# A change to a kernel

A Trainium2 kernel in raw Bass. Each change is traced through the code before it is run; then its result is given, and at the end why.

## The inputs

The reference program's inputs, by name, type and shape:

~~~text
L0_attn_x: float32 [2, 1024, 128]
L0_attn_ln1_g: float32 [128]
L0_attn_ln1_b: float32 [128]
L0_attn_ln2_g: float32 [128]
L0_attn_ln2_b: float32 [128]
L0_attn_W1: float32 [256, 128]
L0_attn_b1: float32 [256]
L0_attn_W2: float32 [128, 256]
L0_attn_b2: float32 [128]
L0_attn_in_proj_w: float32 [512, 128]
L0_attn_conv_w: float32 [256, 1, 4]
L0_attn_conv_b: float32 [256]
L0_attn_x_proj_w: float32 [96, 256]
L0_attn_dt_proj_w: float32 [256, 64]
L0_attn_dt_proj_b: float32 [256]
L0_attn_A_log: float32 [256, 16]
L0_attn_D_param: float32 [256]
L0_attn_out_proj_w: float32 [128, 256]
L0_ffn_gate_w: float32 [128, 8]
L0_ffn_gate_b: float32 [8]
L0_ffn_w1: float32 [8, 128, 128]
L0_ffn_b1: float32 [8, 128]
L0_ffn_w2: float32 [8, 128, 128]
L0_ffn_b2: float32 [8, 128]
L0_ffn_w3: float32 [8, 128, 128]
L0_ffn_b3: float32 [8, 128]
L1_attn_Wq: float32 [128, 128]
L1_attn_Wk: float32 [128, 128]
L1_attn_Wv: float32 [128, 128]
L1_attn_Wr: float32 [128, 128]
L1_ffn_router_w: float32 [8, 128]
L1_ffn_w13: float32 [8, 128, 512]
L1_ffn_w2: float32 [8, 256, 128]
L2_attn_W_in: float32 [4384, 128]
L2_attn_b_in: float32 [4384]
L2_attn_conv_w: float32 [2304, 4]
L2_attn_dt_bias: float32 [32]
L2_attn_A_log: float32 [32]
L2_attn_D: float32 [32]
L2_attn_norm_w: float32 [2048]
L2_attn_W_out: float32 [128, 2048]
L2_attn_b_out: float32 [128]
L2_ffn_gate_W: float32 [128, 8]
L2_ffn_W1: float32 [8, 128, 64]
L2_ffn_b1: float32 [8, 64]
L2_ffn_W2: float32 [8, 64, 128]
L2_ffn_b2: float32 [8, 128]
L2_ffn_Ws1: float32 [128, 64]
L2_ffn_bs1: float32 [64]
L2_ffn_Ws2: float32 [64, 128]
L2_ffn_bs2: float32 [128]
L2_ffn_route_scale: float32 []
L3_attn_W: float32 [128, 384]
L3_attn_b: float32 [384]
L3_ffn_W1: float32 [128, 512]
L3_ffn_b1: float32 [512]
L3_ffn_W2: float32 [512, 128]
L3_ffn_b2: float32 [128]
~~~

## The kernel

This version passes the check below. Parts that the changes do not touch are left out, as marked.

~~~python
from contextlib import ExitStack
import concourse.bass as bass
from concourse import mybir
ALU = mybir.AluOpType
ACT = mybir.ActivationFunctionType
AX = mybir.AxisListType
F32 = mybir.dt.float32
BF16 = mybir.dt.bfloat16
RMAX = bass.bass_isa.ReduceOp.max
P = 128
BATCH, SEQ = 2, 1024
T = BATCH * SEQ
BL = 512
NB = T // BL
NT = T // P
# ... lines 16 to 18 left out
E = 8
DI, DS, DR, DC = 256, 16, 64, 4
MI = DI // P
QB = 128.0
GROUPS = 4
GL = SEQ // GROUPS
I1 = 256
H2, P2, N2 = 32, 64, 128
INTER = H2 * P2
CT = INTER // P
HE = 64
# ... lines 30 to 36 stand in the diff
    ("b_q", 1), ("b_k", 1), ("b_v", 1), ("c1", F3 // P), ("c2", 1),
]
VCOL = {}
# ... lines 40 to 43 left out
TILE_W = [("gate", P), ("h", P), ("out", P), ("gate_bias", 1), ("h_bias", 1), ("taps", DC), ("norm_w", 1)]
TW = sum(c for _, c in TILE_W)
TCOL = {n: sum(c for _, c in TILE_W[:k]) for k, (n, _) in enumerate(TILE_W)}
# ... lines 47 to 53 stand in the diff
POOLED = [("f1", P, E * P), ("f2", P, E * P), ("f3", P, E * P)]
LATE = [
    ("w_bc", P, 2 * N2), ("ew1", P, E * HE), ("ew2", P, E * HE),
# ... lines 57 to 77 left out
def build(nc, a, out, upto=4):
    ctx = ExitStack()
    with ctx:
# ... lines 81 to 84 left out
        def stages(prefix, each, **engines):
            ns = sems(prefix, each)
            for eng, names in engines.items():
                ns[eng] = ctx.enter_context(nc.semaphore(f"{prefix}_{eng}"))
                at = 0
                for item in names.split():
                    name, count = item.split(":")
                    ns[name] = at
                    at += int(count)
            return ns
        ps = ctx.enter_context(nc.psum_tensor("ps", [P, 8, BL], F32))
        spent = sb("spent", [P, 4 * DI])
        W = {n: sb("w_" + n, [p, c])[:, :] for n, p, c in FIRST if n not in ("in_proj", "w1", "w2")}
# ... lines 98 to 106 left out
        ident = sb("ident", [P, P])
# ... lines 108 to 116 left out
        A = sb("A", [P, MI * DS])
        ssum = sb("ssum", [P, BATCH, SEQ])
        sq, lnv = ssum[:, 0, :].rearrange("p (k t) -> p k t", t=BL), ssum[:, 1, :].rearrange("p (k t) -> p k t", t=BL)
        rs = sb("rs", [P, 2, BL])
        gam = sb("gam", [P, 4, 8])
        rt = sb("rt", [P, NT, 4 * E])
        rw = sb("rw", [P, 6, NT, E])
        rm = sb("rm", [P, 4, NT])
        rwb = sb("rwb", [P, 2, NT, E], BF16)
        rtf = sb("rtf", [4 * E, T])
        rtb = sb("rtb", [4 * E, T], BF16)
        pad = work[:, 11 * T:11 * T + 2 * BATCH * (DC - 1 + SEQ)].rearrange("p (j t) -> p j t", j=2 * BATCH)
        parts = sb("parts", [96, T], BF16)
        part_tmp = sb("part_tmp", [32, 2, BL], BF16)
# ... lines 131 to 139 left out
        wo_t = sb("wo_t", [P, 2, P])
# ... lines 141 to 143 left out
        def V(name, k=0, p=P):
            return vec[0:p, VCOL[name] + k:VCOL[name] + k + 1]
        def blk(t, k):
            return t[:, k * BL:(k + 1) * BL]
# ... lines 148 to 152 left out
        slot = lambda n: work[:, n * T:(n + 1) * T]
# ... lines 154 to 156 left out
        X = slot(0)
        XN = slot(1)
        S = slot(2)
        load = sems("load", "x vec weights pooled late experts row")
        const = sems("const", "fill ready")
# ... lines 162 to 173 stand in the diff
        m2 = stages("m2", pe="dt_mm:1 bc_mm:8 cum:1 tot:1 cumT:1 bt:4 gt:4 rms:4",
                    act="arow:1 dt_soft:1 dec:1 cdec:1 hi_mid:8 neg:4 bc:4 bt_out:4 rstd:4",
                    dve="row:1 dt_biased:1 bc_conv:2 dt:1 adt:1 acum:1 dec_sub:1 parts:4 bc_conv1:2 gt_out:4 s_out:4",
                    each="mid bc_pad bc_tap w_in0 w_in1 h_mm h_pad h_tap g_mm sg conv hc tr hdt hdd rows_const rows0 rows1 arg L sdo_mm sdo st first_state rec M yoff ydiag yd ystar y_sum y sqr ss wo outp first_out")
        f2 = stages("f2", pe="logit:1 picked_T:1 y:4", act="sig:1 y_out:4 g:4", dve="picked:1 x_out:4", each="rt_out h gelu wbc hw")
        m3 = stages("m3", pe="qk:8 v:4", act="qk_out:8 v_out:4", dve="s_out:2", each="s peak e p pT pT_out o o_out")
# ... lines 180 to 185 stand in the diff
        block = ctx.enter_context(nc.Block())
        def norm_pe(pe, r, src, ready=None, ready_at=0, use=None):
            def var(k):
# ... lines 189 to 208 left out
        def norm_dve(dve, own, r, src, dst, gain=None, bias=None):
            def scale(k):
# ... lines 211 to 240 left out
        def top2(dve, own, score, ind):
            cur, eq, t, pick = rw[:, 2], rw[:, 3], rw[:, 4], rw[:, 5]
            bc = lambda m: m.unsqueeze(2).to_broadcast([P, NT, E])
# ... lines 244 to 264 left out
        X1, H0 = slot(6), slot(3)
        gated = [slot(4), slot(5)]
        zgate = [slot(4), slot(5)]
        seqs = lambda n: slots(n, 2).rearrange("p (b t) -> p b t", t=SEQ)
        XS, DL, DX = seqs(7), seqs(9), seqs(11)
# ... lines 270 to 274 left out
        bc_whole = slot(2)[0:2 * DS, :]
        pair = lambda bank: ps[:, bank:bank + 2, :]
        flat_pair = lambda bank: pair(bank).rearrange("p k t -> p (k t)")
# ... lines 278 to 285 stand in the diff
            for k in range(NB):
                pe.wait_ge(norm["out"], NB * 1 + k + 1)
                for m in range(MI):
                    n = MI * k + m
                    if n >= 4:
                        pe.wait_ge(m0["act"], m0["biased"] + n - 3)
                    pe.matmul(ps[:, 4 + n % 4, :], W["w1"][:, m * P:(m + 1) * P], blk(H0, k),
                              start=True, stop=True).then_inc(m0["pe"], 1)
        def l0_down_pe(pe):
            for k in range(NB):
                pe.wait_ge(m0["dve"], m0["gated"] + MI * (k + 1))
                if k >= 2:
                    pe.wait_ge(m0["dve"], m0["x1"] + k - 1)
                for m in range(MI):
                    mm = pe.matmul(ps[:, k % 2, :], W["w2"][:, m * P:(m + 1) * P], blk(gated[m], k),
                                   start=(m == 0), stop=(m == MI - 1))
                mm.then_inc(m0["pe"], 1)
# ... lines 303 to 309 stand in the diff
                    n = 2 * MI * k + m
                    if n >= 4:
# ... lines 312 to 340 stand in the diff
            def add_up(u):
                b, m, n = UNITS[u]
                if n == 0 and u:
                    pe.wait_ge(m0["act"], m0["sum_out"] + MI * b + m)
                pe.wait_ge(m0["state"], u + 1)
                for h in range(2):
# ... lines 347 to 353 stand in the diff
            for u in range(len(UNITS)):
                if u + 1 < len(UNITS):
                    pe.wait_ge(m0["drive"], u + 1)
# ... lines 357 to 370 left out
        def l0_up_act(act):
# ... lines 372 to 376 left out
            for k in range(NB):
                for m in range(MI):
                    act.wait_ge(m0["pe"], m0["up"] + MI * k + m + 1)
                    act.activation(blk(gated[m], k), ps[:, 4 + (MI * k + m) % 4, :], ACT.Identity,
                                   bias=V("b1", m)).then_inc(m0["act"], 1)
        def l0_act(act, own):
            norm_act(act, 2, H0)
            for k in range(NB):
                b, h = divmod(k, NB // BATCH)
# ... lines 386 to 416 stand in the diff
            for u, (b, m, n) in enumerate(UNITS):
                if u >= 1:
                    act.wait_ge(m0["scan"], u)
                act.activation(pair(DABANK), in_halves(DL[:, MI * b + m, :]), ACT.Exp,
                               scale=A[:, m * DS + n:m * DS + n + 1]).then_inc(m0["decay"], 1)
# ... lines 422 to 436 left out
        def l0_clip_dve(dve):
            for k in range(NB):
                for m in range(MI):
                    dve.wait_ge(m0["act"], m0["biased"] + MI * k + m + 1)
                    dve.tensor_scalar(blk(gated[m], k), blk(gated[m], k), 1.0, -1.0, ALU.min, ALU.max).then_inc(m0["dve"], 1)
# ... lines 442 to 451 stand in the diff
            dve.wait_ge(m0["gamma"], 1)
            own(dve.tensor_scalar(g, gam[:, 2, 0:GROUPS], EPS, None, ALU.add))
            own(dve.reciprocal(g, g))
            own(dve.tensor_scalar(g, g, QB, None, ALU.mult))
        def l0_scale_dve(dve, own, k):
            lim = QB - EPS
            for h in range(BL // GL):
                part = X1[:, k * BL + h * GL:k * BL + (h + 1) * GL]
                q = (k * BL // GL + h) % GROUPS
                own(dve.tensor_scalar(part, part, gam[:, 3, q:q + 1], lim, ALU.mult, ALU.min))
            dve.tensor_scalar(blk(X1, k), blk(X1, k), -lim, None, ALU.max).then_inc(m0["dve"], 1)
# ... lines 463 to 505 stand in the diff
                if u >= 4:
                    dve.wait_ge(m0["ysum"], u - 3)
                dve.tensor_tensor(h, DX[:, MI * b + m, :], flat_pair(BMM), ALU.mult).then_inc(m0["drive"], 1)
                dve.wait_ge(m0["drive"], u + 1)
                dve.wait_ge(m0["decay"], u + 1)
                dve.tensor_tensor_scan(h, flat_pair(DABANK), h, 0.0, ALU.mult, ALU.add).then_inc(m0["scan"], 1)
            for j in range(BATCH * MI):
                dve.wait_ge(m0["act"], m0["sum_out"] + j + 1)
# ... lines 514 to 516 left out
            dve.wait_ge(f0["summed"], E * NB)
            dve.tensor_reduce(vsum[:, :], vacc[:, :].rearrange("p (e k) -> p e k", k=NB), AX.X, ALU.add).then_inc(f0["dve"], 1)
# ... lines 519 to 527 stand in the diff
                pool.wait_ge(m0["scan"], u + 1)
                pool.wait_ge(c_in[u % 3], 16 * (u // 3 + 1))
                pool.tensor_tensor(HS[u % 4], HS[u % 4], CB[u % 3], ALU.mult).then_inc(m0["state"], 1)
            f0_weigh_pool(pool, E * NB - 1)
        def picked_pe(pe, g, bank=4):
            pe.wait_ge(g["dve"], g["picked"] + 1)
# ... lines 534 to 539 left out
        def picked_out_dve(dve, g, bank=4):
            dve.wait_ge(g["pe"], g["picked_T"] + 1)
            dve.tensor_copy(rtf[:, :].rearrange("p (k t) -> p k t", t=BL), ps[0:4 * E, bank:bank + 4, :]).then_inc(g["rt_out"], 1)
        lg, pr = slot(11)[0:E, :], slot(12)[0:E, :]
        EX, EY = 2, 3
        r1 = [ssum[:, 0, u * BL:(u + 1) * BL] for u in range(2)]
        r2 = [ssum[:, 1, u * BL:(u + 1) * BL] for u in range(2)]
        r3 = w_t[:, :, :].rearrange("p u c -> p (u c)")[:, 0:BL]
# ... lines 548 to 589 left out
            pool.tensor_tensor(r3, r3, wbc[q % 2], ALU.mult).then_inc(f0["pooled"], 1)
        def f0_pe(pe):
            pe.wait_ge(load["weights"], 16 * len(SOON))
            for k in range(NB):
                pe.wait_ge(norm["out"], NB * 0 + k + 1)
                pe.matmul(ps[0:E, 4 + k, :], W["gate0"][:, :], blk(XN, k), start=True, stop=True).then_inc(f0["pe"], 1)
            pe.wait_ge(f0["act"], f0["lg"] + NB)
            l0_up_pe(pe)
            pe.wait_ge(f0["dve"], f0["probs"] + BATCH)
            for i in range(NT):
                mm = pe.transpose(ps[:, 2, i * E:(i + 1) * E], pr[:, i * P:(i + 1) * P], ident[0:E, 0:E])
# ... lines 601 to 615 stand in the diff
            for k in range(NB):
                act.wait_ge(f0["pe"], f0["logit"] + k + 1)
                act.activation(blk(lg, k), ps[0:E, 4 + k, :], ACT.Identity, bias=V("gate_b", 0, E)).then_inc(f0["act"], 1)
            for b in range(BATCH):
                act.wait_ge(f0["dve"], f0["top"] + b + 1)
# ... lines 621 to 628 stand in the diff
                dve.tensor_reduce(gmx[0:E, b:b + 1], lg[:, b * SEQ:(b + 1) * SEQ], AX.X, ALU.max, negate=True).then_inc(f0["dve"], 1)
            l0_norm_dve(dve, own)
# ... lines 631 to 635 left out
            l0_clip_dve(dve)
            l0_peak_dve(dve, own)
# ... lines 638 to 649 stand in the diff
            act.activation(vT[:, :], ps[0:E, 4, 0:P], ACT.Copy).then_inc(f0["act"], 1)
        def gate_act(act, f):
            for k in range(NB):
                act.wait_ge(f["pe"], f["mix"] + k + 1)
                act.activation(blk(G, k), ps[:, 4 + k, :], ACT.Silu).then_inc(f["act"], 1)
        def gate_block(dve, own, f, s_ready, s_at, k):
            dve.wait_ge(f["act"], f["g"] + k + 1)
            dve.wait_ge(s_ready, s_at + k + 1)
            own(dve.tensor_tensor(blk(S, k), blk(S, k), blk(G, k), ALU.mult))
            dve.tensor_tensor(blk(X, k), blk(X, k), blk(S, k), ALU.add).then_inc(f["dve"], 1)
# ... lines 660 to 669 left out
        NH, LAG, N1 = len(hid), 5, E * NB
        share_bc = [ssum[:, u, h * BL:(h + 1) * BL] for u in range(2) for h in range(2)]
        share_in = [f1["w_in0"], f1["w_in1"], f1["w_in2"], f1["w_in3"]]
        by_expert = rw[:, 0].rearrange("p i e -> p (i e)")
# ... lines 674 to 680 stand in the diff
        OUT = {k: COMB[BATCH - 1] + 1 + k for k in range(NB)}
        soft_buf = lambda j: (QW, PW)[j // NB][:, 4 * (j % NB):4 * (j % NB) + 4, :]
        at_step = lambda plan, n: [j for j, step in plan.items() if step == n]
        def l1_side_pe(pe, n):
            for j in at_step(SOFT, n):
                k, b = j % NB, j % NB // (NB // BATCH)
                if j == NB:
                    pe.wait_ge(m1["dve"], m1["wk_scaled"] + BATCH)
                elif j:
                    pe.wait_ge(m1["weighted"], j)
                for i in range(4):
                    mm = pe.matmul(four(SIDE)[:, i, :], tile(XN, 4 * k + i), W["wq"] if j < NB else wks[:, b, :], start=True, stop=True)
                mm.then_inc(m1["soft_mm"], 1)
            for b in at_step(GQ, n):
                pe.wait_ge(m1["weighted"], NB)
                if b:
                    pe.wait_ge(m1["dve"], m1["wk_scaled"] + b)
                for i in range(TB):
                    mm = pe.matmul(ps[:, SIDE, 0:P], ones_1[:, :], QW[:, b * TB + i, :], start=(i == 0), stop=(i == TB - 1))
                mm.then_inc(m1["pe"], 1)
            for b in at_step(GK, n):
                pe.wait_ge(m1["weighted"], 2 * NB)
                if b:
                    pe.wait_ge(m1["dve"], m1["wv_scaled"] + b)
                for i in range(TB):
                    mm = pe.matmul(ps[:, SIDE, 0:1], PW[:, b * TB + i, :], ones_1[:, 0:1], start=(i == 0), stop=(i == TB - 1))
                mm.then_inc(m1["pe"], 1)
            for b in at_step(COMB, n):
                pe.wait_ge(m1["dve"], m1["wv_scaled"] + BATCH if b == 0 else m1["comb_out"] + b)
                pe.matmul(ps[:, SIDE, 0:P], wvs[:, b, :], W["wr"], start=True, stop=True).then_inc(m1["pe"], 1)
            for k in at_step(OUT, n):
                if k == 0:
                    pe.wait_ge(m1["dve"], m1["comb_out"] + BATCH)
                else:
                    pe.wait_ge(m1["act"], m1["s_out"] + k)
                pe.matmul(ps[:, SIDE, :], wcomb[:, k // (NB // BATCH), :], blk(XN, k), start=True, stop=True).then_inc(m1["pe"], 1)
# ... lines 717 to 723 left out
        def l1_side_dve(dve, own, n):
            bc = lambda v: v.unsqueeze(2).to_broadcast([P, 4, P])
            for j in at_step(SOFT, n - 1):
                peak = stat[:, 0, 0:4]
# ... lines 728 to 763 left out
        def l1_pe(pe):
# ... lines 765 to 787 left out
            def logits(k):
# ... lines 789 to 793 left out
                if k == 2:
                    ups(0)
# ... lines 796 to 803 stand in the diff
                    ups(n)
                if n == 1:
                    pe.wait_ge(f1["dve"], f1["shared"] + 1)
                    pe.transpose(ps[:, TURN_BANK, 0:P], by_expert, ident[:, :]).then_inc(f1["pe"], 1)
# ... lines 808 to 830 left out
        def l1_dve(dve, own):
            bc = lambda v: v.unsqueeze(2).to_broadcast([P, NT, E])
# ... lines 833 to 844 left out
            dve.wait_ge(m1["act"], m1["exps"] + 1)
# ... lines 846 to 850 left out
            chosen_share(dve, own, rw[:, 0], 1e-6)
            dve.tensor_tensor(by_expert.rearrange("p (e i) -> p i e", i=NT), rw[:, 1], bc(rm[:, 2, :]), ALU.mult).then_inc(f1["dve"], 1)
# ... lines 853 to 860 stand in the diff
            own(dve.tensor_tensor(rw[:, 1], score, rt[:, :, 0:E], ALU.mult))
            own(dve.tensor_reduce(rm[:, 2, :], rw[:, 1], AX.X, ALU.add))
# ... lines 863 to 865 left out
        def share(dve, own, score, floor):
            bc = lambda v: v.unsqueeze(2).to_broadcast([P, NT, E])
# ... lines 868 to 904 left out
        def l2_sync(sp):
            def load_tile(n):
                sp.dma_start(w_t[:, n % 2, :], a["tile_w"][:, (n % CT) * TW:(n % CT + 1) * TW]).then_inc((m2["w_in0"], m2["w_in1"])[n % 2], 16)
            def load_rows(n):
                b, t = divmod(n, CT)
                here = slice(b * SEQ, (b + 1) * SEQ)
                for h in range(2):
                    of_head = slice(2 * t + h, 3 * H2, H2)
                    r = ROW0 + 3 * h
                    rows = (m2["rows0"], m2["rows1"])[n % 2]
# ... lines 915 to 1205 left out
        def l2_dve(dve, own):
# ... lines 1207 to 1240 left out
            def convolve(n, u):
                dve.wait_ge(m2["h_tap"], n + 1)
                for tap in range(K3):
                    c = dve.scalar_tensor_tensor(HC[u], HP[:, tap:tap + SEQ], par(u, "taps", tap), HC[u], ALU.mult, ALU.add)
                    if tap < K3 - 1:
                        own(c)
                c.then_inc(m2["conv"], 1)
# ... lines 1248 to 1269 left out
            def recur(n, b, t, k):
# ... lines 1271 to 1275 left out
                for c in range(max(4 * k, 1), halves[k][1]):
                    for h in range(2):
                        cols = slice(h * P2, (h + 1) * P2)
# ... lines 1279 to 1312 left out
            for k in range(NB):
# ... lines 1314 to 1318 left out
                dve.tensor_scalar(blk(S, k), blk(S, k), V("b_out"), None, ALU.add).then_inc(m2["dve"], 1)
        def stairs(pool, own, part):
            u, what = divmod(part, STAIRS // 2)
            w, m = arg_w[:, u, :, :], arg_m[:, u, :, :, :].rearrange("k c h l -> k (c h) l")
            def corner(t, keep, fill):
                edge, step = 2 * PAIRED, 1 if fill == 0.0 else 0
                rows = t.shape[1]
                low, high = t[:, :, 0:edge].rearrange("k c (i j) -> k c i j", j=2), t[:, :, edge:]
# ... lines 1327 to 1333 stand in the diff
            if what == 0:
                pool.memset(w, 1.0)
                own(pool.memset(m, 0.0))
# ... lines 1337 to 1491 left out
        def l3_act(act, own):
# ... lines 1493 to 1500 left out
            for r in range(ROWS + 1):
                if r < ROWS:
# ... lines 1503 to 1506 left out
                    act.activation(prob[r % 2][:, 0:w * P],
                                   ps[:, 2 * (r % 2):2 * (r % 2) + 2, :].rearrange("p k t -> p (k t)")[:, 0:w * P], ACT.Exp,
                                   bias=stat[:, 1, r:r + 1], scale=SC1, accum_out=stat[:, 2, r:r + 1]).then_inc(m3["e"], 1)
                    act.wait_ge(f3["h"], r + 1)
                    act.activation(mid[r // (F3 // P)][r % (F3 // P)], ps[:, H_BANK, :], ACT.Relu,
                                   bias=V("c1", r % (F3 // P))).then_inc(f3["relu"], 1)
# ... lines 1513 to 1530 left out
                    dve.tensor_scalar(stat[:, 1, r:r + 1], stat[:, 0, r:r + 1], -SC1, None, ALU.mult).then_inc(m3["peak"], 1)
# ... lines 1532 to 1537 left out
        def f3_pe(pe):
            M = F3 // P
# ... lines 1540 to 1556 left out
        def _(sp):
            for k in range(NB):
                sp.dma_start(blk(X, k), a["x"][:, k * BL:(k + 1) * BL]).then_inc(load["x"], 16)
# ... lines 1560 to 1562 left out
            for n, _, _ in POOLED:
                sp.dma_start(W[n], a[n]).then_inc(load["pooled"], 16)
            sp.wait_ge(load["weights"], 16 * len(SOON))
# ... lines 1566 to 1580 stand in the diff
                sp.dma_start(CB[u % 3], bc_rows[DS + n:DS + n + 1, b * SEQ:(b + 1) * SEQ].to_broadcast([P, SEQ])).then_inc(c_in[u % 3], 16)
                if u % 2:
                    q = u // 2
                    if q >= 2:
                        sp.wait_ge(f0["pooled"], q - 1)
                    sp.dma_start(wbc[q % 2], w_rows[q // NB:q // NB + 1, (q % NB) * BL:(q % NB + 1) * BL].to_broadcast([P, BL])).then_inc(w_in[q % 2], 16)
            sp.wait_ge(f0["summed"], E * NB)
# ... lines 1588 to 1602 left out
        def _(pool):
# ... lines 1604 to 1628 left out
            for t, w in ((sel2, P2), (sel, P)):
                for k in range(3):
                    ins = pool.affine_select(t[:, :, :], t[:, :, :], [[-1, H2], [0, w]], ALU.not_equal, 1.0,
                                             base=-H2 * k, channel_multiplier=1)
                    if k == 2 and w == P:
# ... lines 1634 to 1640 stand in the diff
                l2_pool(pool, own)
        @block.tensor
# ... lines 1643 to 1694 left out
def layout(inputs):
    import numpy as np
    f = {k: np.asarray(v) for k, v in inputs.items()}
    a0, f0, a1, f1 = ({k.split(p)[1]: v for k, v in f.items() if k.startswith(p)}
# ... lines 1699 to 1701 left out
    cols = lambda v: v.reshape(-1, P).T
    taps = lambda w: w.reshape(-1, P, w.shape[-1]).transpose(1, 0, 2).reshape(P, -1)
    rows = lambda w: w.reshape(-1, P, w.shape[-1]).transpose(1, 0, 2).reshape(P, -1)
    def low(v):
        z = np.zeros((P, 1), np.float32)
        z[:v.size, 0] = v.reshape(-1)
        return z
# ... lines 1709 to 1715 stand in the diff
        eb1=cols(f2["b1"].reshape(-1)), sb1=low(f2["bs1"]), sb2=cols(f2["bs2"]),
        route_scale=np.broadcast_to(f2["route_scale"].reshape(1, 1), (P, 1)),
        b_q=cols(a3["b"][:P]), b_k=cols(a3["b"][P:2 * P]), b_v=cols(a3["b"][2 * P:]),
# ... lines 1719 to 1721 left out
    tile_w = dict(
        gate=by_tile(w_in[:, :INTER]), h=by_tile(w_in[:, INTER:2 * INTER]), out=by_tile(rows(a2["W_out"].T)),
        gate_bias=by_tile(cols(a2["b_in"][:INTER])), h_bias=by_tile(cols(a2["b_in"][INTER:2 * INTER])),
        taps=by_tile(taps(a2["conv_w"][:INTER])), norm_w=by_tile(cols(a2["norm_w"])))
    per_expert = lambda w: w.transpose(1, 0, 2).reshape(w.shape[1], -1)
    out = dict(
        x=f["L0_attn_x"].reshape(T, P).T,
        vec=np.concatenate([vectors[n] for n, _ in VECTORS], axis=1),
# ... lines 1730 to 1736 stand in the diff
        w_bc=w_in[:, 2 * INTER:2 * INTER + 2 * N2], w_dt=w_in[:, 2 * INTER + 2 * N2:],
        gate2=f2["gate_W"], ew1=per_expert(f2["W1"]), ew2=rows(f2["W2"].reshape(E * HE, P)),
        eb2=np.concatenate([np.zeros((E, P), np.float32)] + [f2["b2"]] * 3), sw1=f2["Ws1"], sw2=f2["Ws2"],
# ... lines 1740 to 1752 left out
~~~

## The check

Each version is built for the chip and then run in the instruction-level simulator with its race detector on. The run must end, and the outputs must be finite and agree with the reference within bounds. A version can fail by a data race, a semaphore race, a deadlock, NaN or inf, wrong values, a read of memory that it has not written, or a refusal by the build. The simulator fills memory that was never written with NaN and refuses most reads of bytes that still belong to an earlier tile.

## Change 1, to the kernel above

~~~diff
--- before.py
+++ after.py
@@ -30,7 +30,7 @@
 F3 = 512
 VECTORS = [
     ("ln1_g", 1), ("ln1_b", 1), ("ln2_g", 1), ("ln2_b", 1), ("b1", MI), ("b2", 1),
-    ("conv_w", MI * DC), ("conv_b", MI), ("dt_b", MI), ("a_log", MI * DS), ("d", MI),
+    ("conv_w", MI * DC), ("conv_b", MI), ("a_log", MI * DS), ("d", MI),
     ("gate_b", 1), ("fb1", E), ("fb2", E), ("fb3", E),
     ("bc_bias", 2), ("bc_conv", 2 * DC), ("b_out", 1), ("d2", CT),
     ("eb1", E * HE // P), ("sb1", 1), ("sb2", 1), ("route_scale", 1),
@@ -47,7 +47,7 @@
 SOON = [("gate0", P, E), ("w1", P, DI), ("w2", P, MI * P)]
 FIRST = SOON + [
     ("in_proj", P, 2 * DI), ("x_proj", P, MI * (DR + 2 * DS)),
-    ("dt_proj", DR, DI), ("out_proj", P, MI * P),
+    ("dt_proj", DR + 1, DI), ("out_proj", P, MI * P),
     ("wq", P, P), ("wk", P, P), ("wvT", P, P), ("wr", P, P), ("router", P, E),
     ("w_dt", P, H2), ("gate2", P, E), ("eb2", 4 * E, P), ("sw1", P, HE), ("sw2", HE, P),
 ]
@@ -162,12 +162,12 @@
         act_own, dve_own, pool_own = (ctx.enter_context(nc.semaphore(n)) for n in ("act_own", "dve_own", "pool_own"))
         NORM = "mean centred square var log rstd out"
         norm = sems("norm", NORM)
-        m0 = stages("m0", pe="up:8 down:4 proj:16 xd:8 dtp:8 outp:4",
-                    act="sign:3 biased:8 evac:16 xs:4 xd_out:4 e_ready:8 sum_out:4",
-                    dve="weff:1 gated:8 x1:4 peak:1 scaled:4 conv:4 bc:4 delta:8 dtx:4 ygate:4 s_out:4",
-                    each="gamma b_mm c_out c_rows c_in0 c_in1 c_in2 ysum decay drive scan state")
+        m0 = stages("m0", pe="up:8 down:4 proj:16 outp:4",
+                    act="sign:3 biased:8 evac:16 sum_out:4",
+                    dve="weff:1 gated:8 x1:4 peak:1 scaled:4 ygate:4 s_out:4",
+                    each="gamma xd dtp group_peak dt_ones xs xd_out e_ready conv bc b_lo delta dtx b_mm c_out c_rows c_in0 c_in1 c_in2 ysum decay drive scan state")
         f0 = stages("f0", pe="logit:4 probs_T:1 picked_T:1 vT:1 mix:4", act="lg:4 exps:2 v_out:1 g:4",
-                    dve="top:2 probs:2 probs_out:1 picked:1 v:1 x_out:4", each="rt_out rows w_in0 w_in1 h1 h2 h3 r1 r2 r3 pooled summed")
+                    dve="top:2 probs:2 probs_out:1 picked:1 v:1 x_out:4", each="rt_out rows ind_in w_in0 w_in1 h1 h2 h3 r1 r2 r3 pooled summed")
         m1 = stages("m1", pe="logit:1 gq:2 gk:2 comb:2 s:4", act="exps:1 s_out:4",
                     dve="sub:1 wk_scaled:2 wv_scaled:2 comb_out:2", each="soft_mm less_max exp weighted")
         f1 = stages("f1", pe="shares_T:1", act="g:4", dve="shared:1 x_out:4", each="rt_out rows w_in0 w_in1 w_in2 w_in3 gate silu up h weighed y")
@@ -180,6 +180,7 @@
         f3 = stages("f3", pe="y:4", act="g:4", dve="x_out:4", each="h relu")
         ends = [f0, f1, f2, f3]
         done = sems("done", "stored")
+        ind_rows = nc.dram_tensor("ind_rows", [E, T], F32, kind="Internal").ap()
         w_rows = nc.dram_tensor("w_rows", [E, T], F32, kind="Internal").ap()
         share_rows = nc.dram_tensor("share_rows", [E, T], F32, kind="Internal").ap()
         bc_rows = nc.dram_tensor("bc_rows", [2 * DS, T], F32, kind="Internal").ap()
@@ -278,8 +279,8 @@
         in_halves = lambda t: t.rearrange("p (k t) -> p k t", t=BL)
         UNITS = [(b, m, s) for b in range(BATCH) for m in range(MI) for s in range(DS)]
         tmp4 = slot(13).rearrange("p (k t) -> p k t", t=BL)
-        dt_low = slot(11)[0:DR, :]
-        bc_rest = slot(12)[0:32, :].rearrange("p (k t) -> p k t", t=BL)
+        dt_low = slot(3)[0:DR + 1, :]
+        bc_rest = rs[0:32, :, :]
         def l0_up_pe(pe):
             norm_pe(pe, 1, XN, norm["out"])
             pe.wait_ge(m0["dve"], m0["weff"] + 1)
@@ -303,7 +304,6 @@
         def l0_pe(pe):
             pe.wait_ge(load["weights"], 16 * len(FIRST))
             norm_pe(pe, 2, X1, m0["dve"], m0["scaled"])
-            pe.wait_ge(f0["rt_out"], 1)
             for k in range(NB):
                 pe.wait_ge(norm["out"], NB * 2 + k + 1)
                 for m in range(2 * MI):
@@ -312,29 +312,44 @@
                         pe.wait_ge(m0["act"], m0["evac"] + n - 3)
                     pe.matmul(ps[:, 4 + m, :], W["in_proj"][:, m * P:(m + 1) * P], blk(H0, k),
                               start=True, stop=True).then_inc(m0["pe"], 1)
-            for k in range(NB):
+            f0_turn_pe(pe)
+            def project_x(k):
                 b, h = divmod(k, NB // BATCH)
-                pe.wait_ge(m0["act"], m0["xs"] + MI * (b + 1))
+                pe.wait_ge(m0["xs"], MI * (b + 1))
+                if k == 0:
+                    pe.wait_ge(f0["rt_out"], 1)
                 if k >= 2:
-                    pe.wait_ge(m0["act"], m0["xd_out"] + k - 1)
+                    pe.wait_ge(m0["xd_out"], k - 1)
                     pe.wait_ge(m0["c_out"], k - 1)
-                    pe.wait_ge(m0["dve"], m0["bc"] + k - 1)
+                    pe.wait_ge(m0["bc"], k - 1)
                 for part, (c0, c1) in enumerate(((0, DR), (DR, DR + 2 * DS))):
                     for m in range(MI):
                         mm = pe.matmul(ps[0:c1 - c0, 2 * (k % 2) + part, :],
                                        W["x_proj"][:, m * (DR + 2 * DS) + c0:m * (DR + 2 * DS) + c1],
                                        XS[:, MI * b + m, h * BL:(h + 1) * BL], start=(m == 0), stop=(m == MI - 1))
-                    mm.then_inc(m0["pe"], 1)
-            for k in range(NB):
-                pe.wait_ge(m0["act"], m0["xd_out"] + k + 1)
+                    mm.then_inc(m0["xd"], 1)
+            def project_dt(k):
+                pe.wait_ge(m0["xd_out"], k + 1)
+                if k == 0:
+                    pe.wait_ge(m0["dt_ones"], 1)
+                    pe.wait_ge(m0["act"], m0["evac"] + 2 * MI * NB)
+                if k >= 2:
+                    pe.wait_ge(m0["delta"], k - 1)
                 for m in range(MI):
-                    n = MI * k + m
-                    if n >= 4:
-                        pe.wait_ge(m0["dve"], m0["delta"] + n - 3)
-                    pe.matmul(ps[:, 4 + n % 4, :], W["dt_proj"][:, m * P:(m + 1) * P], blk(dt_low, k),
-                              start=True, stop=True).then_inc(m0["pe"], 1)
+                    mm = pe.matmul(ps[:, 4 + MI * (k % 2) + m, :], W["dt_proj"][:, m * P:(m + 1) * P], blk(dt_low, k), start=True, stop=True)
+                mm.then_inc(m0["dtp"], 1)
+            project_x(0)
+            project_x(1)
+            project_dt(0)
+            project_dt(1)
+            project_x(2)
+            project_x(3)
+            project_dt(2)
+            project_dt(3)
             def spread(u):
                 b, _, n = UNITS[u]
+                if b == 1:
+                    pe.wait_ge(m0["b_lo"], NB)
                 for h in range(2):
                     mm = pe.matmul(ps[:, BMM + h, :], sel[:, n, :], parts[:, b * SEQ + h * BL:b * SEQ + (h + 1) * BL], start=True, stop=True)
                 mm.then_inc(m0["b_mm"], 1)
@@ -347,7 +362,7 @@
                     mm = pe.matmul(ps[:, YACC + h, :], ident[:, :], HS[u % 4][:, h * BL:(h + 1) * BL],
                                    start=(n == 0), stop=(n == DS - 1))
                 mm.then_inc(m0["ysum"], 1)
-            pe.wait_ge(m0["dve"], m0["bc"] + NB)
+            pe.wait_ge(m0["b_lo"], NB // BATCH)
             pe.wait_ge(const["ready"], 3)
             spread(0)
             pe.wait_ge(load["pooled"], 16 * len(POOLED))
@@ -386,31 +401,48 @@
                 for m in range(2 * MI):
                     act.wait_ge(m0["pe"], m0["proj"] + 2 * MI * k + m + 1)
                     if m < MI:
-                        act.activation(pad[:, MI * b + m, DC - 1 + h * BL:DC - 1 + (h + 1) * BL], ps[:, 4 + m, :],
-                                       ACT.Copy).then_inc(m0["act"], 1)
+                        act.activation(pad[:, MI * b + m, DC - 1 + h * BL:DC - 1 + (h + 1) * BL], ps[:, 4 + m, :], ACT.Copy)
+                        act.activation(DL[:, MI * b + m, h * BL:(h + 1) * BL], ps[:, 4 + m, :], ACT.Identity,
+                                       scale=V("conv_w", m * DC + DC - 1), bias=V("conv_b", m)).then_inc(m0["act"], 1)
                     else:
                         act.activation(blk(zgate[m - MI], k), ps[:, 4 + m, :], ACT.Silu).then_inc(m0["act"], 1)
-            for j in range(BATCH * MI):
-                act.wait_ge(m0["dve"], m0["conv"] + j + 1)
-                act.activation(XS[:, j, :], DL[:, j, :], ACT.Silu).then_inc(m0["act"], 1)
-            for k in range(NB):
-                act.wait_ge(m0["pe"], m0["xd"] + 2 * k + 1)
-                act.activation(blk(dt_low, k), ps[0:DR, 2 * (k % 2), :], ACT.Copy).then_inc(m0["act"], 1)
-                act.wait_ge(m0["pe"], m0["xd"] + 2 * k + 2)
-                act.wait_ge(m0["dve"], m0["bc"] + k + 1)
+            def gate_xs(j):
+                act.wait_ge(m0["conv"], j + 1)
+                act.activation(XS[:, j, :], DL[:, j, :], ACT.Silu).then_inc(m0["xs"], 1)
+            def low_out(k):
+                act.wait_ge(m0["xd"], 2 * k + 1)
+                act.activation(blk(dt_low[0:DR, :], k), ps[0:DR, 2 * (k % 2), :], ACT.Copy).then_inc(m0["xd_out"], 1)
+            def rows_out(k):
+                act.wait_ge(m0["xd"], 2 * k + 2)
+                act.wait_ge(m0["bc"], k + 1)
                 act.activation(blk(bc_whole, k), ps[0:2 * DS, 2 * (k % 2) + 1, :], ACT.Copy).then_inc(m0["c_out"], 1)
+            def soft_plus(k):
+                act.wait_ge(m0["dtp"], k + 1)
+                if k >= 2:
+                    act.wait_ge(m0["delta"], k - 1)
+                t = tmp4[:, MI * (k % 2):MI * (k % 2 + 1), :]
+                own(act.activation(t, pair(4 + MI * (k % 2)), ACT.Abs))
+                own(act.activation(t, t, ACT.Exp, scale=-1.0))
+                act.activation(t, t, ACT.Ln, bias=1.0).then_inc(m0["e_ready"], 1)
+            f0_turn_act(act)
+            gate_xs(0)
+            gate_xs(1)
+            low_out(0)
+            low_out(1)
+            gate_xs(2)
+            rows_out(0)
+            rows_out(1)
+            gate_xs(3)
             act.preload_act_table_set("natural_log_exp_and_others")
-            for k in range(NB):
-                for m in range(MI):
-                    n = MI * k + m
-                    act.wait_ge(m0["pe"], m0["dtp"] + n + 1)
-                    if n >= 2:
-                        act.wait_ge(m0["dve"], m0["delta"] + n - 1)
-                    t = tmp4[:, n % 2, :]
-                    own(act.activation(t, ps[:, 4 + n % 4, :], ACT.Abs, bias=V("dt_b", m)))
-                    own(act.activation(t, t, ACT.Exp, scale=-1.0))
-                    act.activation(t, t, ACT.Ln, bias=1.0).then_inc(m0["act"], 1)
-            act.wait_ge(m0["dve"], m0["delta"] + MI * NB)
+            soft_plus(0)
+            low_out(2)
+            low_out(3)
+            soft_plus(1)
+            rows_out(2)
+            rows_out(3)
+            soft_plus(2)
+            soft_plus(3)
+            act.wait_ge(m0["delta"], NB)
             def sum_out(j):
                 act.wait_ge(m0["ysum"], DS * (j + 1))
                 act.activation(in_halves(DX[:, j, :]), pair(YACC), ACT.Copy).then_inc(m0["act"], 1)
@@ -442,10 +474,11 @@
             for k in range(NB):
                 dve.wait_ge(m0["pe"], m0["down"] + k + 1)
                 dve.scalar_tensor_tensor(blk(X1, k), ps[:, k % 2, :], V("b2"), blk(XN, k), ALU.add, ALU.add).then_inc(m0["dve"], 1)
+                dve.wait_ge(m0["dve"], m0["x1"] + k + 1)
+                dve.tensor_reduce(gam[:, 0, 2 * k:2 * k + 2], blk(X1, k).rearrange("p (g t) -> p g t", t=GL), AX.X, ALU.max,
+                                  apply_absolute_value=True).then_inc(m0["group_peak"], 1)
         def l0_peak_dve(dve, own):
-            dve.wait_ge(m0["dve"], m0["x1"] + NB)
-            own(dve.tensor_reduce(gam[:, 0, :], X1.rearrange("p (g t) -> p g t", t=GL), AX.X, ALU.max,
-                                  apply_absolute_value=True))
+            dve.wait_ge(m0["group_peak"], NB)
             dve.tensor_tensor(gam[:, 1, 0:GROUPS], gam[:, 0, 0:GROUPS], gam[:, 0, GROUPS:], ALU.max).then_inc(m0["dve"], 1)
         def l0_factor_dve(dve, own):
             g = gam[:, 3, 0:GROUPS]
@@ -463,43 +496,48 @@
         def l0_dve(dve, own):
             own(dve.memset(pad[:, :, 0:DC - 1], 0.0))
             norm_dve(dve, own, 2, X1, H0, V("ln2_g"), V("ln2_b"))
-            for b in range(BATCH):
+            f0_route_dve(dve, own)
+            def convolve(j):
+                b, m = divmod(j, MI)
                 dve.wait_ge(m0["act"], m0["evac"] + 2 * MI * (NB // BATCH) * (b + 1))
-                for m in range(MI):
-                    j = MI * b + m
-                    own(dve.tensor_scalar(DL[:, j, :], pad[:, j, DC - 1:DC - 1 + SEQ], V("conv_w", m * DC + DC - 1),
-                                          V("conv_b", m), ALU.mult, ALU.add))
-                    for i in range(DC - 1):
-                        c = dve.scalar_tensor_tensor(DL[:, j, :], pad[:, j, i:i + SEQ], V("conv_w", m * DC + i),
-                                                     DL[:, j, :], ALU.mult, ALU.add)
-                        if i < DC - 2:
-                            own(c)
-                    c.then_inc(m0["dve"], 1)
-            for k in range(NB):
-                dve.wait_ge(m0["pe"], m0["xd"] + 2 * k + 2)
+                for i in range(DC - 1):
+                    c = dve.scalar_tensor_tensor(DL[:, j, :], pad[:, j, i:i + SEQ], V("conv_w", m * DC + i),
+                                                 DL[:, j, :], ALU.mult, ALU.add)
+                    if i < DC - 2:
+                        own(c)
+                c.then_inc(m0["conv"], 1)
+            def high_part(k):
+                dve.wait_ge(m0["xd"], 2 * k + 2)
                 src = ps[0:32, 2 * (k % 2) + 1, :]
-                r, tb = bc_rest[:, k % 2, :], part_tmp[0:32, k % 2, :]
                 own(dve.tensor_copy(blk(parts[0:32, :], k), src))
-                own(dve.tensor_tensor(r, src, blk(parts[0:32, :], k), ALU.subtract))
-                own(dve.tensor_copy(tb, r))
-                own(dve.tensor_copy(blk(parts[32:64, :], k), tb))
-                dve.tensor_tensor(blk(parts[64:96, :], k), r, tb, ALU.subtract).then_inc(m0["dve"], 1)
-            dve.wait_ge(m0["act"], m0["xs"] + BATCH * MI)
-            dve.wait_ge(m0["dve"], m0["bc"] + NB)
-            for k in range(NB):
+                if k >= 2:
+                    dve.wait_ge(m0["b_lo"], k - 1)
+                dve.tensor_tensor(bc_rest[:, k % 2, :], src, blk(parts[0:32, :], k), ALU.subtract).then_inc(m0["bc"], 1)
+            def step_size(k):
                 b, h = divmod(k, NB // BATCH)
-                for m in range(MI):
-                    n, j = MI * k + m, MI * b + m
-                    d = DL[:, j, h * BL:(h + 1) * BL]
-                    dve.wait_ge(m0["act"], m0["e_ready"] + n + 1)
-                    own(dve.tensor_scalar(d, ps[:, 4 + n % 4, :], V("dt_b", m), 0.0, ALU.add, ALU.max))
-                    dve.tensor_tensor(d, d, tmp4[:, n % 2, :], ALU.add).then_inc(m0["dve"], 1)
-            dve.wait_ge(m0["dve"], m0["delta"] + MI * NB)
-            dve.wait_ge(m0["pe"], m0["dtp"] + MI * NB)
-            for j in range(BATCH * MI):
-                dve.tensor_tensor(DX[:, j, :], DL[:, j, :], XS[:, j, :], ALU.mult).then_inc(m0["dve"], 1)
-            dve.wait_ge(m0["dve"], m0["dtx"] + BATCH * MI)
-            dve.wait_ge(m0["c_rows"], 16 * NB)
+                dve.wait_ge(m0["e_ready"], k + 1)
+                dve.scalar_tensor_tensor(DL[:, MI * b:MI * (b + 1), h * BL:(h + 1) * BL], pair(4 + MI * (k % 2)), 0.0,
+                                         tmp4[:, MI * (k % 2):MI * (k % 2 + 1), :], ALU.max, ALU.add).then_inc(m0["delta"], 1)
+            def step_x(b):
+                dve.wait_ge(m0["delta"], NB // BATCH * (b + 1))
+                for j in range(MI * b, MI * (b + 1)):
+                    dve.tensor_tensor(DX[:, j, :], DL[:, j, :], XS[:, j, :], ALU.mult).then_inc(m0["dtx"], 1)
+            convolve(0)
+            convolve(1)
+            convolve(2)
+            high_part(0)
+            high_part(1)
+            convolve(3)
+            high_part(2)
+            high_part(3)
+            for k in range(NB // BATCH):
+                step_size(k)
+            step_x(0)
+            for k in range(NB // BATCH, NB):
+                step_size(k)
+            step_x(1)
+            dve.wait_ge(m0["dtx"], BATCH * MI)
+            dve.wait_ge(m0["c_rows"], 16 * NB // BATCH)
             for u, (b, m, n) in enumerate(UNITS):
                 h = HS[u % 4]
                 dve.wait_ge(m0["b_mm"], u + 1)
@@ -519,9 +557,17 @@
             for k in range(NB):
                 dve.wait_ge(m0["pe"], m0["outp"] + k + 1)
                 dve.tensor_tensor(blk(S, k), ps[:, k, :], blk(X1, k), ALU.add).then_inc(m0["dve"], 1)
-        def l0_pool(pool):
+        def l0_pool(pool, own):
             pool.wait_ge(m0["dve"], m0["peak"] + 1)
             pool.partition_all_reduce(gam[:, 2, 0:GROUPS], gam[:, 1, 0:GROUPS], P, RMAX).then_inc(m0["gamma"], 1)
+            pool.wait_ge(m0["pe"], m0["proj"] + 2 * MI * NB)
+            pool.memset(dt_low[DR:DR + 1, :], 1.0).then_inc(m0["dt_ones"], 1)
+            for k in range(NB):
+                tb = part_tmp[0:32, k % 2, :]
+                pool.wait_ge(m0["bc"], k + 1)
+                own(pool.tensor_copy(tb, bc_rest[:, k % 2, :]))
+                pool.tensor_copy(blk(parts[32:64, :], k), tb)
+                pool.tensor_tensor(blk(parts[64:96, :], k), bc_rest[:, k % 2, :], tb, ALU.subtract).then_inc(m0["b_lo"], 1)
             for u in range(len(UNITS)):
                 if u % 2 and u >= 3:
                     f0_weigh_pool(pool, u // 2 - 1)
@@ -601,15 +647,17 @@
             mm.then_inc(f0["pe"], 1)
             pe.wait_ge(m0["act"], m0["biased"] + MI * NB)
             l0_down_pe(pe)
-            pe.wait_ge(m0["dve"], m0["x1"] + NB)
+        by_expert0 = [rw[:, k].rearrange("p i e -> p (i e)") for k in (1, 2)]
+        def f0_turn_pe(pe):
             pe.wait_ge(f0["dve"], f0["picked"] + 1)
-            for i in range(NT):
-                mm = pe.transpose(ps[0:2 * E, 4 + i // 4, (i % 4) * P:(i % 4 + 1) * P], rt[:, i, 0:2 * E], ident[:, :])
+            for k in range(2):
+                mm = pe.transpose(ps[:, 0, k * P:(k + 1) * P], by_expert0[k], ident[:, :])
             mm.then_inc(f0["pe"], 1)
         def f0_mix_pe(pe):
             pe.wait_ge(f0["dve"], f0["v"] + 1)
             pe.transpose(ps[0:E, 4, 0:P], vsum[:, :], ident[:, :]).then_inc(f0["pe"], 1)
             pe.wait_ge(f0["act"], f0["v_out"] + 1)
+            pe.wait_ge(f0["ind_in"], 16)
             for k in range(NB):
                 pe.matmul(ps[:, 4 + k, :], vT[:, :], blk(rtf[0:E, :], k), start=True, stop=True).then_inc(f0["pe"], 1)
         def f0_act(act, own):
@@ -621,8 +669,9 @@
                 act.activation(pr[:, b * SEQ:(b + 1) * SEQ], lg[:, b * SEQ:(b + 1) * SEQ], ACT.Exp,
                                bias=gmx[0:E, b:b + 1], accum_out=gsm[0:E, b:b + 1]).then_inc(f0["act"], 1)
             l0_up_act(act)
+        def f0_turn_act(act):
             act.wait_ge(f0["pe"], f0["picked_T"] + 1)
-            act.activation(rtf[0:2 * E, :].rearrange("p (k t) -> p k t", t=BL), ps[0:2 * E, 4:8, :], ACT.Copy).then_inc(f0["rt_out"], 1)
+            act.activation(wo_t[:, :, :], ps[:, 0, 0:2 * P].rearrange("p (k t) -> p k t", t=P), ACT.Copy).then_inc(f0["rt_out"], 1)
         def f0_dve(dve, own):
             for b in range(BATCH):
                 dve.wait_ge(f0["act"], f0["lg"] + (b + 1) * NB // BATCH)
@@ -638,12 +687,15 @@
             dve.wait_ge(f0["pe"], f0["probs_T"] + 1)
             dve.wait_ge(const["ready"], 2)
             dve.tensor_copy(rw[:, 0], ps[:, 2, 0:NT * E].rearrange("p (i e) -> p i e", e=E)).then_inc(f0["dve"], 1)
+            l0_factor_dve(dve, own)
+            for k in range(NB):
+                l0_scale_dve(dve, own, k)
+        def f0_route_dve(dve, own):
             dve.wait_ge(f0["dve"], f0["probs_out"] + 1)
             top2(dve, own, rw[:, 0], rt[:, :, 0:E])
-            dve.tensor_tensor(rt[:, :, E:2 * E], rw[:, 0], rt[:, :, 0:E], ALU.mult).then_inc(f0["dve"], 1)
-            l0_factor_dve(dve, own)
-            for k in range(NB):
-                l0_scale_dve(dve, own, k)
+            ind, w = (t.rearrange("p (e i) -> p i e", i=NT) for t in by_expert0)
+            dve.tensor_copy(ind, rt[:, :, 0:E])
+            dve.tensor_tensor(w, rw[:, 0], rt[:, :, 0:E], ALU.mult).then_inc(f0["dve"], 1)
         G = slot(13)
         def f0_v_act(act):
             act.wait_ge(f0["pe"], f0["vT"] + 1)
@@ -674,7 +726,7 @@
         shares_T = wo_t[:, 0, :]
         GATE_BANK, UP_BANK, Y_BANK, TURN_BANK = (4, 5), (6, 0), (1, 2), 3
         SIDE = 7
-        SOFT = {j: 2 * j + 2 * (j // NB) for j in range(2 * NB)}
+        SOFT = {j: LAG + 2 * j + 2 * (j // NB) for j in range(2 * NB)}
         GQ = {b: SOFT[NB - 1] + 2 + b for b in range(BATCH)}
         GK = {b: SOFT[2 * NB - 1] + 2 + b for b in range(BATCH)}
         COMB = {b: GK[BATCH - 1] + 1 + b for b in range(BATCH)}
@@ -796,8 +848,6 @@
                 if k == NB - 1:
                     mm.then_inc(m1["pe"], 1)
             norm_pe(pe, 3, X, f0["dve"], f0["x_out"], logits)
-            pe.wait_ge(m1["dve"], m1["sub"] + 1)
-            l1_side_pe(pe, 0)
             for n in range(1, N1 + LAG):
                 if n < N1:
                     gates(n)
@@ -853,8 +903,8 @@
             for n in range(1, N1):
                 hidden(n)
                 l1_side_dve(dve, own, n)
-                if n in (N1 - 4, N1 - 2):
-                    gate_block(dve, own, f1, m1["act"], m1["s_out"], (n - (N1 - 4)) // 2)
+                if n in (N1 - 3, N1 - 1):
+                    gate_block(dve, own, f1, m1["act"], m1["s_out"], (n - (N1 - 3)) // 2)
             for k in range(2, NB):
                 gate_block(dve, own, f1, m1["act"], m1["s_out"], k)
         def chosen_share(dve, own, score, floor):
@@ -1327,7 +1377,7 @@
                 pool.affine_select(low, low, [[0, rows], [1, PAIRED], [0, 2]], keep, fill, base=-step, channel_multiplier=-1)
                 own(pool.affine_select(high, high, [[0, rows], [1, P - edge]], keep, fill, base=PAIRED - step, channel_multiplier=-1))
             if part == 0:
-                pool.wait_ge(m0["pe"], m0["dtp"] + NB * MI)
+                pool.wait_ge(m0["dtp"], NB)
                 pool.wait_ge(m0["b_mm"], len(UNITS))
                 own(pool.memset(causal[:, :], 1.0))
                 own(pool.affine_select(causal[:, :], causal[:, :], [[1, P]], ALU.is_ge, 0.0, base=0, channel_multiplier=-1))
@@ -1566,15 +1616,19 @@
             for n, _, _ in FIRST[len(SOON):]:
                 sp.dma_start(W[n], a[n]).then_inc(load["weights"], 16)
             sp.dma_start(dtr[:, :], a["dt_row"].to_broadcast([P, 3 * H2])).then_inc(load["row"], 16)
-            sp.wait_ge(f0["rt_out"], 1)
-            sp.dma_start(w_rows[:, :], rtf[E:2 * E, :]).then_inc(f0["rows"], 16)
-            for k in range(NB):
+            def store_rows(k):
                 sp.wait_ge(m0["c_out"], k + 1)
                 sp.dma_start(bc_rows[:, k * BL:(k + 1) * BL], blk(bc_whole, k)).then_inc(m0["c_rows"], 16)
+            sp.wait_ge(f0["rt_out"], 1)
+            for k, rows in enumerate((ind_rows, w_rows)):
+                sp.dma_start(rows.rearrange("e (i t) -> (e i) t", t=P), wo_t[:, k, :]).then_inc(f0["rows"], 16)
+            sp.wait_ge(f0["rows"], 32)
+            sp.dma_start(rtf[0:E, :], ind_rows[:, :]).then_inc(f0["ind_in"], 16)
+            for k in range(NB):
+                store_rows(k)
             sp.wait_ge(m0["c_rows"], 16 * NB)
-            sp.wait_ge(f0["rows"], 16)
             sp.wait_ge(norm["out"], NB * 3)
-            sp.wait_ge(m0["dve"], m0["delta"] + MI * NB)
+            sp.wait_ge(m0["delta"], NB)
             for u, (b, _, n) in enumerate(UNITS):
                 if u >= 3:
                     sp.wait_ge(m0["state"], u - 2)
@@ -1634,7 +1688,7 @@
                         ins.then_inc(const["ready"], 1)
                     else:
                         own(ins)
-            l0_pool(pool)
+            l0_pool(pool, own)
             if upto >= 2:
                 l1_pool(pool, own)
             if upto >= 3:
@@ -1709,7 +1763,7 @@
     vectors = dict(
         ln1_g=cols(a0["ln1_g"]), ln1_b=cols(a0["ln1_b"]), ln2_g=cols(a0["ln2_g"]), ln2_b=cols(a0["ln2_b"]),
         b1=cols(a0["b1"]), b2=cols(a0["b2"]), conv_w=taps(a0["conv_w"][:, 0, :]), conv_b=cols(a0["conv_b"]),
-        dt_b=cols(a0["dt_proj_b"]), a_log=taps(a0["A_log"]), d=cols(a0["D_param"]), gate_b=low(f0["gate_b"]),
+        a_log=taps(a0["A_log"]), d=cols(a0["D_param"]), gate_b=low(f0["gate_b"]),
         fb1=f0["b1"].T, fb2=f0["b2"].T, fb3=f0["b3"].T,
         bc_bias=cols(a2["b_in"][2 * INTER:2 * INTER + 2 * N2]), bc_conv=taps(a2["conv_w"][INTER:]), b_out=cols(a2["b_out"]),
         d2=cols(np.repeat(a2["D"], P2)),
@@ -1730,7 +1784,7 @@
         dt_row=np.stack([a2["b_in"][2 * INTER + 2 * N2:], a2["dt_bias"], a2["A_log"]]).reshape(1, -1),
         tile_w=np.concatenate([tile_w[n] for n, _ in TILE_W], axis=2).reshape(P, -1),
         w1=a0["W1"].T, w2=rows(a0["W2"].T), in_proj=a0["in_proj_w"].T, x_proj=rows(a0["x_proj_w"].T),
-        dt_proj=a0["dt_proj_w"].T, out_proj=rows(a0["out_proj_w"].T), gate0=f0["gate_w"],
+        dt_proj=np.concatenate([a0["dt_proj_w"].T, a0["dt_proj_b"][None, :]], axis=0), out_proj=rows(a0["out_proj_w"].T), gate0=f0["gate_w"],
         f1=per_expert(f0["w1"]), f2=per_expert(f0["w2"]), f3=per_expert(f0["w3"]),
         wq=a1["Wq"], wk=a1["Wk"], wvT=a1["Wv"].T, wr=a1["Wr"], router=f1["router_w"].T,
         w13=per_expert(f1["w13"]), w2e=rows(f1["w2"].reshape(E * I1, P)),
~~~

### Trace

1. The diff, hunk by hunk.
 - VECTORS and `vec` lose `dt_b`; `dt_proj` gains a row, 65 by 256.
 - `m0` is re-split: xd, dtp, xs, xd_out, conv, bc, b_lo, delta, dtx and others get own semaphores; `f0` gains `ind_in`; DRAM `ind_rows` is new.
 - `dt_low` moves to slot 3, `bc_rest` to `rs`.
 - PE: picked transposes go to bank 0; `project_x`/`project_dt` interleave; spread waits `b_lo`.
 - ACT: evac also writes `DL`; order of `gate_xs`, `low_out`, `rows_out`, `soft_plus`.
 - DVE: per-block `group_peak`, `convolve`, `high_part`, `step_size`, `step_x`, and the wait on `c_rows` drops to `16 * NB // BATCH`.
 - Pool: ones row, low parts of `parts`. Routing goes through `by_expert0`, `wo_t`, DRAM.
 - Layer 1: SOFT shifts by LAG, the n=0 side step goes, gate_block moves one step.
 - SP: `store_rows`, two row stores, `ind_in` load. Layout follows.

2. Stage counts. `m0["act"]` is sign 3, biased 8, evac 16, sum_out 4, so sum_out starts at 27. The evac loop increments once per (k, m), 4 x 4 = 16; the Copy to `pad` now has no increment, but ACT is strict FIFO, and the following activation carries it. `m0["dve"]` is 1+8+4+1+4+4+4 and all removed names now increment elsewhere. The counts agree.

3. `dt_low` in slot 3 is H0. Could ACT or Pool overwrite H0 while in_proj reads it? Pool waits `m0["proj"] + 16`. ACT's `low_out(0)` waits `xd` 1, produced by a PE matmul after all 16 projections, and the Trainium skill (TensorE) says matmuls complete in program order. `project_dt(0)` waits `xd_out` 1 and `dt_ones` 1, so row 64 is written before the read. The bias row times 1.0 restores `dt_b`. Closed.

4. `pad` spans 4 x 1027 = 4108 columns from slot 11, so 12 columns lie in slot 13, where `tmp4` is. Could `soft_plus(0)` destroy the tail that `convolve(3)` reads (up to column 3081+2+1024)? ACT runs `gate_xs(3)` first, waiting `conv` 4. `step_x` writes DX over `pad` only after DVE's own convolutions. Both are ordered.

5. PSUM banks. The turn writes bank 0, columns 0:256, after `picked`; ACT copies it and raises `rt_out`; `project_x(0)` waits `rt_out` 1 before reusing bank 0. `project_x(2)` waits `xd_out` 1, `c_out` 1 and `bc` 1, so banks 0 and 1 are free of readers. `project_dt(0)` waits evac 16 for banks 4 and 5; `project_dt(2)` waits `delta` 1, whose DVE read follows ACT's `e_ready` 1. In bank 1, `rows_out(k)` waits `bc` k+1, so ACT and DVE do not read together.

6. Deadlock test. PE order: x0 x1 dt0 dt1 x2 x3 dt2 dt3. x0 needs `xs` 2 from `conv` 2. dt0 needs `low_out(0)`. x2 needs `xs` 4, from `convolve(3)`, which follows `high_part(1)`, needing `xd` 4 from x1. ACT's `rows_out(0)` needs `bc` 1, available. x3 needs `c_out` 2. ACT's `soft_plus(0)` needs dt0, then `low_out(2)` needs x2. `high_part(2)` needs `b_lo` 1, and Pool needs only `bc`. dt2 needs `delta` 1, after `high_part(3)`. No cycle.

7. Parts. DVE writes `rs` and `parts[0:32]`; `bc` k+1 reaches Pool, which copies to `tb` under `own`, then writes rows 32:64 and 64:96. `spread` waits `b_lo` 2 for b=0 and 4 for b=1. These increments come from one FIFO engine, so the partial counts name known blocks. `high_part(2)` waits `b_lo` 1 before reusing `rs` half 0. Fine.

8. Routing. `ind` and `w` views put (e, i) in column e*16+i, and the transpose puts it on that partition. The DRAM view `"e (i t) -> (e i) t"` has 8*16 = 128 rows of 128. SP waits `rows` 32, the full total of two stores, before reading `ind_rows`; `f0_mix_pe` waits `ind_in` 16. `top2` uses `rw[:, 2]` as scratch, overwritten afterwards on the same engine. Values agree.

9. Layer 1: SOFT runs 5..21 (j=7: 5+14+2), GQ 13, 14, GK 23, 24, COMB 25, 26, OUT 27..30, within N1+LAG = 37. The removed `sub` wait is covered at n=1 by `f1["shared"]`, which follows on DVE. gate_block at 29 and 31 waits `s_out` by name.

10. `c_rows`. SP runs `store_rows(k)` for k = 0..3: `sp.wait_ge(m0["c_out"], k + 1)`, then a DMA `.then_inc(m0["c_rows"], 16)`. Total 64. SP's next wait on `c_rows` is 64, after all four are issued. DVE now has `dve.wait_ge(m0["c_rows"], 16 * NB // BATCH)`, 32. Can stores 2 and 3 be in flight before DVE passes 32? `c_out` 3 and 4 come from ACT's `rows_out(2)` and `rows_out(3)`, which wait `xd` and `bc` but nothing on `c_rows`. DVE reaches the wait after `delta` 4, hence after `soft_plus(3)`, hence after `c_out` 4. So all four stores may be outstanding on one semaphore.

11. Does queue order rescue it? The Trainium skill (DMA) says completion is not FIFO per issuing engine, and that with two DMAs in flight on one semaphore a partial count may be filled by the later DMA's engines. So 32 may be met by pieces of stores 2 and 3 while 0 or 1 still reads `bc_whole`. The old wait was 64, the whole total, met by one set only. Nothing separates the two pairs, unlike `load["weights"]`, where SP waits 16 * len(SOON) before issuing the rest. This stands open.

12. What the wait guards: DVE then writes `HS[u % 4]`. The placement of `HS` is in a left-out line, so whether a data race in slot 2 accompanies it cannot be fixed from here. The semaphore fault needs no such line.

13. Weighing. Steps 2 to 9 close. Steps 10 and 11 leave a wait that different increments can meet, present on every schedule because no edge orders the stores. A data race on `bc_whole` is possible second. The forecast is a semaphore race at the DVE wait on `c_rows` for 32.

Verdict before the run: it fails with a semaphore race (chance of passing: 17 in 100).

### Result

The version failed with a data race.

~~~text
PsumBankConflict: PSUM bank conflict (core 0): PE WRITE(ps) and the earlier Activation READ(ps) both use PSUM bank 1, partitions 0-31, and nothing orders them: the earlier instruction is Activation instruction #95 and engine PE is only synchronized with Activation instructions through #94.
Prior Instruction I-6058 : ACT Activation wait:S[m0_bc]>=3 out=[dt.float32@work_set+5120:[[28672, 32], [1, 512]]] in=[dt.float32@ps_set+512:[[4096, 32], [1, 512]], 0, 1, 0] func=ActivationFunctionType.Copy  update:S[m0_c_out]++1
Current Instruction I-1656 :  PE Matmult out=[dt.float32@ps_set+512:[[4096, 128], [1, 512]]] in=[dt.bfloat16@parts_set+512:[[2048, 96], [1, 512]], dt.bfloat16@sel_set:[[4096, 96], [1, 128]]] start_tensor_calc=True stop_tensor_calc=True tile_size=(128, 128) tile_position=(0, 0)  update:S[m0_b_mm]++1
~~~

## Trying a fix

PE wrote PSUM bank 1 from `parts_set+512`, the second half of `spread(0)`, unordered with Activation #95. That one waits `m0_bc` 3, copies bank 1 to `work_set+5120`, block 2 of `bc_whole`: `rows_out(2)`. Before `spread(0)`, PE's latest tie to ACT is `delta` 2 in `project_dt(3)`, hence `soft_plus(1)`, which precedes `rows_out(2)`. The new ACT order and `pe.wait_ge(m0["b_lo"], NB // BATCH)` set it off; `b_lo` names no ACT read. PE must wait for `c_out`; all NB counts also cover bank 3, and `spread(0)` is the first writer affected. The partial wait on `c_rows`, steps 10 and 11, is a second fault: counts of stores 2 and 3 are ordered neither after the wait nor after those counted. DVE needs the total, 64.

~~~diff
--- before.py
+++ after.py
@@ -364,4 +364,5 @@
                 mm.then_inc(m0["ysum"], 1)
             pe.wait_ge(m0["b_lo"], NB // BATCH)
+            pe.wait_ge(m0["c_out"], NB)
             pe.wait_ge(const["ready"], 3)
             spread(0)
@@ -538,5 +539,5 @@
             step_x(1)
             dve.wait_ge(m0["dtx"], BATCH * MI)
-            dve.wait_ge(m0["c_rows"], 16 * NB // BATCH)
+            dve.wait_ge(m0["c_rows"], 16 * NB)
             for u, (b, m, n) in enumerate(UNITS):
                 h = HS[u % 4]
~~~

`c_out` 4 follows both late row copies, so `spread(0)` finds banks 0 and 1 without an ACT reader. `rows_out(3)` needs only `xd` 8, `bc` 4 and `soft_plus(1)`, all fed by earlier PE work, so no cycle arises. `c_rows` totals exactly 64 and SP issues all four stores unconditionally on DVE's later work. The remaining risk is a hidden overlap in left-out lines, such as early ACT writes to `DL` or the layer 1 shift; passing is likelier than not. Chance of passing: 77 in 100.

The patched version failed with a data race.

~~~text
RaceCondition: Single-core race (core 0)
WRITE(rs) without proper synchronization with prior op READ(rs) which is Pool instruction #51, but this WRITE is only synchronized with Pool instructions through #48. The current op is SDMA packets on HWDGE queue of SP (qSPDynamicHW) engines 0,1,2,3,4,5,6,7,8,9,10,11,12,13,14,15 (#35 on engine 0).
Prior Instruction I-704 :  PL TensorTensor out=[dt.bfloat16@parts_set+132096:[[2048, 32], [1, 512]]] in=[dt.float32@rs_set:[[1024, 32], [1, 512]], dt.bfloat16@part_tmp_set:[[1024, 32], [1, 512]]] op=AluOpType.subtract  update:S[m0_b_lo]++1
Current Instruction I-97 :  SP DMACopy out=[dt.float32@rs_set:[[1024, 128], [1, 512]]] in=[dt.float32@w_rows_set:[[0, 128], [1, 512]]] queue=qSPDynamicHW mode=Copy oob_is_err=True cce_op=AluOpType.bypass single_packet=False ant_dge_precooked=True  update:S[f0_w_in0]+=16
~~~

### A second try, on top of the first

The PSUM conflict is gone; another fault that it hid now shows. SP's copy from `w_rows` writes `rs_set`, half 0, evidently `wbc[0]` at `u` 1, while Pool #51 reads that half. Its output `parts_set+132096` is 64 x 2048 + 1024, so it is the subtract for `k` 2. SP is synchronized with Pool only through #48, the end of `k` 1. The change moved `bc_rest` to `rs` and its last readers to Pool, yet SP still relies on `norm["out"]` and `delta`. `delta` leads through `high_part(3)`, which waits `b_lo` 2 only. A repair can make SP wait for all NB `b_lo` counts. Placed before the unit loop, one wait covers both halves and every `wbc` load.

~~~diff
--- before.py
+++ after.py
@@ -1631,4 +1631,5 @@
             sp.wait_ge(norm["out"], NB * 3)
             sp.wait_ge(m0["delta"], NB)
+            sp.wait_ge(m0["b_lo"], NB)
             for u, (b, _, n) in enumerate(UNITS):
                 if u >= 3:
~~~

`b_lo` 4 comes after Pool's last read of `rs`, so both `wbc` halves are free when SP loads them. Pool reaches it from `proj` and `bc` alone, both met before the unit loop needs SP, so no cycle forms, and 4 is the full count. The remaining risk is a third hidden overlap in left-out placements, or in the layer 1 shift, which the run has not reached; that keeps the forecast favourable but not certain. Chance of passing: 77 in 100.

The patched version passed the check.

The last run confirms that the printed `b_lo` wait removes the `rs` race; the patched version was not run on a chip. The `c_rows` total was not tested alone. The patch cures both reported faults. It gives up overlap of `spread(0)` with late row copies and DVE's earlier start. The `b_lo` wait also holds the first `CB` load; it could stand before the `wbc` load. "`proj` and `bc` alone" is false: Pool first waits `m0["peak"] + 1`. The first try also names the lowered `b_lo` wait as a trigger, and that is false: `b_lo` 4 follows `xd` 8 and `bc` 4, neither of which waits for `rows_out(2)`, so a wait for `NB` there would leave the same conflict.

## Why change 1 failed

The Trainium skill's PSUM page gives the rule: a TensorE write and a ScalarE read on one bank and quadrant must be kept apart. On a chip an overlap gives `PSUM_COLLISION` and wrong read data, and an early write would replace the rows before they are copied. Whether the two would meet in time is not run. In the earlier kernel all four `c_out` copies preceded the first `e_ready`, so PE's `delta` waits covered them.

The second reported fault has its own rule: a buffer may be loaded anew only after its last reader, on whichever engine that reader now runs. Before the change DVE did all the `bc_rest` work itself, in slot 12, and `delta` followed it.

The trace in hindsight. Step 5 went wrong. It tested bank reuse between `project_x`, `project_dt` and their readers, and never took `spread(0)` as the next writer of those banks. Step 7 visited `spread` only for the bytes of `parts`. The bank constant is not printed, but `pair(BMM)` could be tested against banks 0 to 3, and the old ACT order stood in the diff.

Step 7 also closed the `rs` buffer with "Fine" after asking only about its reuse by `high_part(2)`. It did not ask what else writes `rs` after Pool's last read. The second run shows that SP does. The placement of `wbc` is not printed, but the diff showed the move of `bc_rest` to `rs` and of its readers to Pool.

The fault of steps 10 and 11 stands by the code: the 32 on `c_rows` may be met by increments of four outstanding stores. No run reported it, since the first one stopped elsewhere and the patched version waits `16 * NB`. Step 13 ranked it first without checking PE's earlier instruction, and its "Steps 2 to 9 close" is false because of steps 5 and 7. Step 6's "Pool needs only `bc`" leaves out Pool's waits on `peak` and `proj`; both are met before `project_x(0)` can run, so its "No cycle" holds.

To carry over. When one engine's instructions are interleaved anew, a buffer moves, or its readers move to another engine, list every reader of each PSUM bank and buffer up to its next writer, and find the wait on the writer that reaches past the last reader.
